# A change to a kernel

A Trainium2 kernel in Tile for eight cores. Each change is traced through the code before it is run; then its result is given, and at the end why.

## The inputs

From the reference program:

~~~python
kernel_name = 'mk_prb_d1_jaxref_r4_da2450'
~~~

The reference program's inputs, by name, type and shape, before any split over the cores:

~~~text
L0_attn_x: bfloat16 [32, 512, 256]
L0_attn_Wq: bfloat16 [256, 256]
L0_attn_bq: bfloat16 [256]
L0_attn_Wk: bfloat16 [256, 256]
L0_attn_bk: bfloat16 [256]
L0_attn_Wv: bfloat16 [256, 256]
L0_attn_bv: bfloat16 [256]
L0_attn_Wp: bfloat16 [256, 256]
L0_attn_bp: bfloat16 [256]
L0_attn_Wo: bfloat16 [256, 256]
L0_attn_bo: bfloat16 [256]
L0_attn_u: bfloat16 [1, 16, 1, 16]
L0_attn_v: bfloat16 [1, 16, 1, 16]
L0_ffn_gate_w: bfloat16 [256, 8]
L0_ffn_w1: bfloat16 [8, 256, 1024]
L0_ffn_w2: bfloat16 [8, 1024, 256]
~~~

## The kernel

This version passes the check below. Parts that the changes do not touch are left out, as marked.

~~~python
import numpy as np
import ml_dtypes
import concourse.bass as bass
from concourse import mybir
BF = mybir.dt.bfloat16
F32 = mybir.dt.float32
U16 = mybir.dt.uint16
I32 = mybir.dt.int32
ACTF = mybir.ActivationFunctionType
ALU = mybir.AluOpType
AX = mybir.AxisListType
NF = 44
KHI = 33
NR = 2 * NF - 1
NP = 88
EPS = 1e-5
SAFE = 70.0
def input_shard_spec():
    return {"L0_attn_x": (("core_a", "core_b", "hbm"), None, None)}
def _tables():
    idx = np.arange(128.0)
    w = 10000.0 ** (-2 * idx / 256)
    fr = np.concatenate([np.linspace(0, w[KHI], NF - KHI), w[:KHI]])
    mm = np.arange(512.0)
    E = np.concatenate([np.sin(mm[:, None] * w), np.cos(mm[:, None] * w)], 1)
    m = mm - 255.5
    B = np.concatenate([np.cos(m[:, None] * fr), np.sin(m[:, None] * fr[1:])], 1)
    M = np.linalg.lstsq(B, E, rcond=1e-13)[0]
    def tab(a):
        a = a[:, None] * fr
        return np.concatenate([np.cos(a), np.sin(a[:, 1:])], 1).T
    j = np.arange(512.0)
    EL = np.zeros((96, 512))
    EU = np.zeros((96, 512))
# ... lines 35 to 39 left out
    CS = np.zeros((96, 2, 512))
# ... lines 41 to 44 left out
    MX = np.zeros((256, 194))
# ... lines 46 to 50 left out
    BPI = np.zeros((1, 194))
# ... lines 52 to 54 left out
def _bf(a):
    return np.ascontiguousarray(a).astype(ml_dtypes.bfloat16)
def kernel(tc, ins, outs):
    nc = tc.nc
    PS = bass.MemoryType.PSUM
    DR = bass.MemoryType.DRAM
# ... lines 61 to 65 left out
    iota = np.tile(np.arange(128.0)[None], (128, 1))
# ... lines 67 to 80 left out
    O_ID, O_IO, O_HM = 0, 128, 256
    O_BP = 4 * 194
# ... lines 83 to 86 left out
    etab_np[0:96] = np.concatenate([EL[:, None], EU[:, None], CS], 1)
    mask_np = np.ascontiguousarray((p[:, None] > p[None, :126] + 1).astype(np.uint16))
    c16_d = nc.inline_tensor(_bf(c16_np), name="c16")
    mxc_d = nc.inline_tensor(_bf(mxc_np), name="mxc")
    c32_d = nc.inline_tensor(np.ascontiguousarray(c32_np), name="c32")
    pe_d = nc.inline_tensor(_bf(ET_np.reshape(2, 128, 512).transpose(1, 0, 2)), name="posenc")
    zr_d = nc.inline_tensor(_bf(np.zeros((32, 4 * 514))), name="zrows")
    et_d = nc.inline_tensor(_bf(etab_np), name="etab")
    mk_d = nc.inline_tensor(mask_np, name="umask")
    vec, act, pool, pe, sp = nc.vector, nc.scalar, nc.gpsimd, nc.tensor, nc.sync
    with (
        tc.tile_pool(name="keep", bufs=1) as keep,
        tc.tile_pool(name="dram", bufs=1, space=DR) as dram,
    ):
        c32 = keep.tile([128, 132], F32, name="c32t")
        act.dma_start(out=c32[:], in_=c32_d[:])
        c16 = keep.tile([128, c16_np.shape[1]], BF, name="c16t")
        act.dma_start(out=c16[:], in_=c16_d[:])
        idb = c16[:, O_ID:O_ID + 128]
        iot = c16[:, O_IO:O_IO + 128]
        id32 = c32[:, 0:128]
        def wload(name, n, eng):
            t = keep.tile([128, 2, n], BF, name=name.lower() + "_w")
            eng.dma_start(out=t[:], in_=ins["L0_" + name].rearrange("(c p) n -> p c n", p=128))
            return t
        gw = wload("ffn_gate_w", 8, act)
        cols_b = keep.tile([128, 5, 2], BF, name="cols_b")
        for i, nm in enumerate(["attn_bq", "attn_bk", "attn_bv"]):
            pool.dma_start(out=cols_b[:, i, :], in_=ins["L0_" + nm].rearrange("(c p) -> p c", p=128))
        for i, nm in enumerate(["attn_u", "attn_v"]):
            pool.dma_start(out=cols_b[:, 3 + i, :],
                           in_=ins["L0_" + nm].rearrange("a h b q -> (a h b q)").rearrange("(c p) -> p c", p=128))
        NG = 16
        KL = [keep.tile([128, 4, 512], BF, name=f"KL{i}") for i in range(2)]
        KU = [keep.tile([128, 4, 512], BF, name=f"KU{i}") for i in range(2)]
        GP = [keep.tile([128, 2, 4, 514], BF, name=f"GP{i}") for i in range(2)]
        GX = [GP[i // 2][:, i % 2] for i in range(4)]
        GX += [keep.tile([128, 4, 514], BF, name=f"GX{i}")[:] for i in range(4, NG)]
        xn = keep.tile([128, 16, 256], BF, name="xn")
        qvT = keep.tile([128, 2, 2048], BF, name="qvT")
        V = keep.tile([128, 16, 16, 17], BF, name="V")
        EV = keep.tile([128, 16, 16, 17], BF, name="EV")
        nk = keep.tile([128, 16, 16], F32, name="nk")
        flag = keep.tile([1, 1], I32, name="flag")
        E = keep.tile([128, 16, 16], BF, name="E")
        scl = keep.tile([128, 16, 16], F32, name="scl")
        h2 = keep.tile([128, 4, 8, 256], BF, name="h2")
        pT = keep.tile([128, 4, 4, 8], F32, name="pT")
        pTb = keep.tile([128, 4, 4, 8], BF, name="pTb")
        posT = keep.tile([128, 4, 32], F32, name="posT")
        sdc = keep.tile([128, 16, 16], F32, name="sdc")
        ATz = keep.tile([128, 2, 2, 192], BF, name="ATz")
        bo_r = keep.tile([1, 256], BF, name="bo_r")
        ones = keep.tile([128, 128], BF, name="ones")
        vec.memset(ones[:], 1.0)
        nm_d = dram.tile([16, 2048], BF, name="nm_d")
        qu_d = dram.tile([256, 2048], BF, name="qu_d")
        k_d = dram.tile([256, 2048], BF, name="k_d")
        pos_d = dram.tile([32, 512], BF, name="pos_d")
        y_d = [dram.tile([512, 256], BF, name=f"y_d{b}") for b in range(3)]
        r_d = [dram.tile([8, 128 * 1024], BF, name=f"r_d{b}") for b in range(3)]
        with (
            tc.tile_pool(name="pro", bufs=1) as pro,
            tc.tile_pool(name="prt", bufs=3) as prt,
            tc.tile_pool(name="pps", bufs=3, space=PS) as pps,
            tc.tile_pool(name="pps1", bufs=1, space=PS) as pps1,
        ):
            x_sb = pro.tile([128, 16, 256], BF, name="x_sb")
# ... lines 155 to 162 left out
            brow = keep.tile([1, 2, 256], BF, name="brow")
            sp.dma_start(out=brow[:, 0, :], in_=ins["L0_attn_bp"].rearrange("(a n) -> a n", a=1))
            sp.dma_start(out=brow[:, 1, :], in_=ins["L0_attn_bo"].rearrange("(a n) -> a n", a=1))
            umask = keep.tile([128, 126], U16, name="umask_t")
            sp.dma_start(out=umask[:], in_=mk_d[:])
            cst = keep.tile([96, 2, 512], BF, name="cst")
            sp.dma_start(out=cst[:], in_=et_d[0:96, 2:4, :])
            warm = pro.tile([128, 1], F32, name="warm")
            act.activation(warm[:], ones[:, 0:1], ACTF.Exp)
            mxc = pro.tile([128, mxc_np.shape[1]], BF, name="mxc_t")
            sp.dma_start(out=mxc[:], in_=mxc_d[:])
            mhalf = pro.tile([128, 16], F32, name="mhalf")
            pool.memset(mhalf[:], -0.5)
            mv = pro.tile([128, 16, 2], F32, name="mv")
            rstd = pro.tile([128, 16], F32, name="rstd")
            xT = pro.tile([128, 2, 2048], BF, name="xT")
            xnT = pro.tile([128, 2, 2048], BF, name="xnT")
            ET = mybir.EngineType
            man = tc.manual_schedule(engines={ET.DVE, ET.Pool, ET.PE, ET.Activation, ET.SP})
            man.__enter__()
            cols = pro.tile([128, 5, 2], F32, name="cols")
            pool.tensor_copy(cols[:], cols_b[:])
            bqu = pro.tile([128, 2], F32, name="bqu")
            bqv = keep.tile([128, 2], F32, name="bqv")
            pool.tensor_tensor(bqu[:], cols[:, 0, :], cols[:, 3, :], op=ALU.add)
            pool.tensor_tensor(bqv[:], cols[:, 4, :], cols[:, 3, :], op=ALU.subtract)
            def flip(src, dst, b):
                for d in range(2):
                    tp = pps.tile([128, 512], BF, name="tp", tag="tp", bufs=2)
                    for t in range(4):
                        pe.transpose(tp[:, t * 128:(t + 1) * 128],
                                     src[:, 4 * b + t, d * 128:(d + 1) * 128], idb)
                    act.copy(dst[:, d, b * 512:(b + 1) * 512], tp[:])
            gs = pps1.tile([128, 8], F32, name="gs", tag="m2")
            for d in range(2):
                pe.matmul(gs[:], ones[:], gw[:, d, :], start=(d == 0), stop=(d == 1))
            gss = pro.tile([128, 8], F32, name="gss")
            act.copy(gss[:], gs[:])
            zp = pps1.tile([128, 16, 8], F32, name="zp", tag="m1")
            for b in range(4):
                for t in range(4 * b, 4 * b + 4):
                    st = prt.tile([128, 6], F32, name="st")
# ... lines 205 to 215 left out
            z = pro.tile([128, 16, 8], F32, name="z")
# ... lines 217 to 221 left out
            zm = pro.tile([128, 16], F32, name="zm")
# ... lines 223 to 225 left out
            zs = pro.tile([128, 16], F32, name="zs")
            vec.tensor_reduce(zs[:], z[:], axis=AX.X, op=ALU.add)
            zr = pro.tile([128, 16], F32, name="zr")
# ... lines 229 to 242 left out
            ptp = pps1.tile([32, 512], F32, name="ptp", tag="m3")
            for t in range(4):
                pe.transpose(ptp[:, t * 128:(t + 1) * 128], pT[:, t].rearrange("p b e -> p (b e)"), id32)
            pr = pro.tile([32, 512], F32, name="pr")
            act.copy(pr[:], ptp[:])
            one_r = pro.tile([32, 512], F32, name="one_r")
            pool.memset(one_r[:], 1.0)
            quT = qvT
            kT = pro.tile([128, 2, 2048], BF, name="kT")
            def project(c):
                cs = slice(c * 512, (c + 1) * 512)
                flip(xn, xnT, c)
                for hf in range(2):
                    hs = slice(hf * 128, (hf + 1) * 128)
                    pq = pps.tile([128, 512], F32, name="pq", tag="pq")
                    for d in range(2):
                        pe.matmul(pq[:], wq[:, d, hs], xnT[:, d, cs], start=(d == 0), stop=(d == 1))
                    act.activation(quT[:, hf, cs], pq[:], ACTF.Identity, bias=bqu[:, hf:hf + 1])
                    pk = pps.tile([128, 512], F32, name="pk", tag="pq")
                    for d in range(2):
                        pe.matmul(pk[:], wk[:, d, hs], xnT[:, d, cs], start=(d == 0), stop=(d == 1))
                    act.activation(kT[:, hf, cs], pk[:], ACTF.Identity, bias=cols[:, 1, hf:hf + 1])
                    sp.dma_start(out=qu_d[hs, cs], in_=quT[:, hf, cs])
                    sp.dma_start(out=k_d[hs, cs], in_=kT[:, hf, cs])
                for t in range(4 * c, 4 * c + 4, 2):
                    pv = pps.tile([128, 2, 256], F32, name="pv", tag="pq")
                    for k in range(2):
                        for d in range(2):
                            pe.matmul(pv[:, k, :], xnT[:, d, (t + k) * 128:(t + k + 1) * 128], wv[:, d, :],
                                      start=(d == 0), stop=(d == 1))
                    act.copy(V[:, t:t + 2, :, 0:16], pv[:].rearrange("p k (h q) -> p k h q", q=16))
            def head_sums(dst, sq):
                for t in range(16):
                    for hf in range(2):
                        pe.matmul(dst[:, t, 8 * hf:8 * hf + 8], sq[:, hf, t * 128:(t + 1) * 128],
                                  c16[:, O_HM + 24 * hf:O_HM + 24 * hf + 8], start=True, stop=True)
            def pos_proj():
                at_f = pro.tile([128, 2, 193], F32, name="at_f")
                for hf in range(2):
                    pa = pps1.tile([128, 194], F32, name="pa", tag="m2")
                    n = 0
                    for d in range(2):
                        for lo in range(2):
                            o = (d * 2 + lo) * 194
                            pe.matmul(pa[:], wp[:, d, hf * 128:(hf + 1) * 128], mxc[:, o:o + 194],
                                      start=(n == 0), stop=False)
                            n += 1
                    pe.matmul(pa[:], brow[0:1, 0, hf * 128:(hf + 1) * 128], mxc[0:1, O_BP:O_BP + 194],
                              start=False, stop=True)
                    act.copy(at_f[:, hf, :], pa[:, 0:193])
                    for par in range(2):
                        pool.tensor_scalar(ATz[:, hf, par, :], at_f[:, hf, 0:192], c32[:, 128 + par:129 + par], None,
                                           op0=ALU.mult)
                pb = pps1.tile([1, 256], F32, name="pb", tag="m2")
                for d in range(2):
                    pe.matmul(pb[:], cols_b[:, 2, d:d + 1], wo[:, d, :], start=(d == 0), stop=False)
                pe.matmul(pb[:], ones[0:1, 0:1], brow[0:1, 1, :], start=False, stop=True)
                act.copy(bo_r[:], pb[:])
            pos_proj()
            for c in range(4):
                for t in range(4 * c, 4 * c + 4):
                    (vec if c == 0 else pool).tensor_scalar(xn[:, t, :], x_sb[:, t, :], mv[:, t, 0:1],
                                                            rstd[:, t:t + 1], op0=ALU.subtract, op1=ALU.mult)
                project(c)
            pool.memset(V[:, :, :, 16:17], 1.0)
            sp.dma_start(out=EV[0:127], in_=V[1:128])
            sp.dma_start(out=EV[127:128, 0:15], in_=V[0:1, 1:16])
            sp.dma_start(out=EV[127:128, 15:16], in_=V[0:1, 15:16])
            wk_a = pro.tile([32, 512], F32, name="wk_a")
            m8 = None
            for r in range(16):
                src = ptp if r == 0 else wk_a
                m8 = prt.tile([32, 8], F32, name="m8")
                vec.max(m8[:], src[:])
                if r < 15:
                    vec.match_replace(wk_a[:], m8[:], src[:], -1.0)
            prd = xT
            pool.memset(prd[:, :, 2047:2048], 0.0)
            psn = pps1.tile([128, 16, 16], F32, name="psn", tag="m1")
            for c in range(4):
                lo, hi = max(512 * c - 1, 0), 512 * c + 511
                for hf in range(2):
                    pool.tensor_tensor(prd[:, hf, lo:hi], quT[:, hf, lo:hi], kT[:, hf, lo + 1:hi + 1], op=ALU.mult)
            for hf in range(2):
                act.activation(xnT[:, hf, :], kT[:, hf, :], ACTF.Square)
            nkp = pps1.tile([128, 16, 16], F32, name="nkp", tag="m2")
            thr = m8[:, 7:8]
            gt = pro.tile([32, 512], F32, name="gt")
            cnt = pro.tile([32, 1], F32, name="cnt")
            vec.tensor_scalar(gt[:], pr[:], thr, 0.0, op0=ALU.is_gt, op1=ALU.add, accum_out=cnt[:])
            eq = pro.tile([32, 512], F32, name="eq")
            vec.tensor_scalar(eq[:], pr[:], thr, None, op0=ALU.is_equal)
            need = pro.tile([32, 1], F32, name="need")
            vec.tensor_scalar(need[:], cnt[:], -1.0, 128.0, op0=ALU.mult, op1=ALU.add)
            ce = pro.tile([32, 512], F32, name="ce")
            vec.tensor_tensor_scan(ce[:], one_r[:], eq[:], 0.0, op0=ALU.mult, op1=ALU.add)
            vec.scalar_tensor_tensor(ce[:], ce[:], need[:], eq[:], op0=ALU.is_le, op1=ALU.mult)
            vec.tensor_tensor(gt[:], gt[:], ce[:], op=ALU.add)
            vec.tensor_tensor_scan(ce[:], one_r[:], gt[:], 0.0, op0=ALU.mult, op1=ALU.add)
            posb = pro.tile([32, 512], BF, name="posb")
            vec.tensor_tensor(posb[:], ce[:], gt[:], op=ALU.mult)
            sp.dma_start(out=pos_d[:], in_=posb[:])
            ptt = pps1.tile([128, 4, 32], BF, name="ptt", tag="m3")
            for t in range(4):
                pe.transpose(ptt[:, t, :], posb[:, t * 128:(t + 1) * 128], idb[0:32, 0:32])
            vec.tensor_copy(posT[:], ptt[:])
            for t in range(16):
# ... lines 350 to 361 left out
        with (
            tc.tile_pool(name="at", bufs=2) as at,
            tc.tile_pool(name="psG", bufs=2, space=PS) as psG,
        ):
            steps = [(b, hg, hh) for b in range(4) for hg in range(4) for hh in range(4)]
            N = len(steps)
            state = {}
            def load_q(g):
                b, hg = divmod(g, 4)
                gx = GX[g % NG]
                qsrc = qu_d[hg * 64:hg * 64 + 64, b * 512:(b + 1) * 512].rearrange("(h q) t -> q h t", q=16)
                sp.dma_start(out=gx[96:112, :, 0:512], in_=qsrc)
                sp.dma_start(out=gx[112:128, :, 1:513], in_=qsrc)
            def load_k(g):
                b, hg = divmod(g, 4)
                ksrc = k_d[hg * 64:hg * 64 + 64, b * 512:(b + 1) * 512].rearrange("(h q) t -> q h t", q=16)
                sp.dma_start(out=KL[g % 2][96:112, :, :], in_=ksrc)
                sp.dma_start(out=KU[g % 2][112:128, :, :], in_=ksrc)
            def unit_mm(u):
                g, j = divmod(u, 4)
                b, hg = divmod(g, 4)
                if j == 0:
                    load_q(g)
                pr_, wch = divmod(j, 2)
                if wch == 0:
                    state["tt"] = [state["fs"].tile([NP, 2, 512], BF, name=f"tt{i}", tag=f"tt{i}", bufs=3) for i in range(2)]
                gas = []
                for i in range(2):
                    h = hg * 4 + pr_ + 2 * i
                    hf, r0, par = h // 8, 32 * ((h % 8) // 2), h % 2
                    state["gn"] = state.get("gn", 0) + 1
                    ga = (psG if state["gn"] % 3 else state["fga"]).tile([96, 512], F32, name="ga", tag="ga")
                    pe.matmul(ga[:], ATz[r0:r0 + 32, hf, par, wch * 96:wch * 96 + 96],
                              qvT[r0:r0 + 32, hf, b * 512:(b + 1) * 512], start=True, stop=True)
                    gas.append(ga)
                state["ga"] = gas
            def unit_mul(u, i):
                wch = u % 2
                vec.tensor_tensor(state["tt"][i][:, wch, :], state["ga"][i][0:NP, :], cst[0:NP, wch, :], op=ALU.mult)
            def unit_adds(u):
                g, j = divmod(u, 4)
                pr_ = j // 2
                def one(i, tt):
                    pool.tensor_tensor(GX[g % NG][0:NP, pr_ + 2 * i, 0:512], tt[:, 0, :], tt[:, 1, :], op=ALU.add)
                return [lambda i=i, tt=state["tt"][i]: one(i, tt) for i in range(2)]
            def unit(u):
                unit_mm(u)
                unit_mul(u, 0)
                unit_mul(u, 1)
                if u % 2 == 1:
                    for f in unit_adds(u):
                        f()
            stores, late = [], []
            def super_exp():
                vec.tensor_scalar(scl[:], sdc[:], 240.0, None, op0=ALU.min)
                act.activation(E[:], scl[:], ACTF.Exp, scale=0.25)
                E4 = E[:].rearrange("p (b t) h -> p b t h", t=4)[:, :, 3, :]
                vec.tensor_scalar(E4, E4, c32[:, 131:132], None, op0=ALU.mult)
            NU = 64
            def row_max():
                with (
                    tc.tile_pool(name="rm", bufs=2) as rm,
                    tc.tile_pool(name="rm1", bufs=1) as rm1,
                    tc.tile_pool(name="psR", bufs=2, space=PS) as psR,
                ):
                    neg = rm1.tile([128, 16, 16], F32, name="neg")
                    for g in range(16):
                        b, hg = divmod(g, 4)
                        ksrc = k_d[hg * 64:hg * 64 + 64, b * 512:(b + 1) * 512].rearrange("(h q) t -> q h t", q=16)
                        sp.dma_start(out=KL[1][96:112, :, :], in_=ksrc)
                        sp.dma_start(out=KU[1][112:128, :, :], in_=ksrc)
                        for hh in range(4):
                            for s in range(4):
                                mm = []
                                for j, kk in enumerate((KL[1], KU[1])):
                                    ps = psR.tile([128, 512], F32, name=f"r{j}")
                                    pe.matmul(ps[:], GX[g][:, hh, 128 * s + j:128 * s + j + 128], kk[:, hh, :],
                                              start=True, stop=True)
                                    sb = rm.tile([128, 512], F32, name=f"rs{j}")
                                    act.copy(sb[:], ps[:])
                                    pool.affine_select(sb[:], sb[:], [[-1 if j == 0 else 1, 512]], ALU.is_ge, -1e30,
                                                       base=128 * s if j == 0 else -128 * s - 2,
                                                       channel_multiplier=1 if j == 0 else -1)
                                    m = rm.tile([128, 1], F32, name=f"rm{j}")
                                    vec.tensor_reduce(m[:], sb[:], axis=AX.X, op=ALU.max)
                                    mm.append(m)
                                vec.tensor_tensor(mm[0][:], mm[0][:], mm[1][:], op=ALU.max)
                                vec.tensor_scalar(neg[:, 4 * b + s, 4 * hg + hh:4 * hg + hh + 1], mm[0][:], -1.0, None,
                                                  op0=ALU.mult)
                    sdm = rm1.tile([128, 16, 16], F32, name="sdm")
                    vec.tensor_scalar(sdm[:], sdc[:], -1.0, None, op0=ALU.mult)
                    for b in range(4):
                        pool.affine_select(sdm[:, 4 * b + 3, :], sdm[:, 4 * b + 3, :], [[0, 16]], ALU.not_equal, 1e30,
                                           base=-127, channel_multiplier=1)
                    negb = rm1.tile([128, 16, 16], BF, name="negb")
                    vec.tensor_tensor(negb[:], neg[:], sdm[:], op=ALU.min)
                    vec.tensor_tensor(sdc[:], sdc[:], negb[:], op=ALU.add)
                    super_exp()
                    nrow = rm1.tile([16, 2048], BF, name="nrow")
                    for t in range(16):
                        ps = psR.tile([16, 128], BF, name="rt")
                        pe.transpose(ps[:], negb[:, t, :], idb)
                        act.copy(nrow[:, t * 128:(t + 1) * 128], ps[:])
                    sp.dma_start(out=nm_d[:], in_=nrow[:])
                    for g in range(16):
                        b, hg = divmod(g, 4)
                        src = nm_d[4 * hg:4 * hg + 4, b * 512:(b + 1) * 512].rearrange("(a h) t -> a h t", a=1)
                        sp.dma_start(out=GX[g][NP:NP + 1, :, 0:512], in_=src)
                        sp.dma_start(out=GX[g][NP + 1:NP + 2, :, 1:513], in_=src)
            with (
                tc.tile_pool(name="fw", bufs=2) as fw,
                tc.tile_pool(name="fs", bufs=1) as fs,
                tc.tile_pool(name="fga", bufs=1, space=PS) as fga,
                tc.tile_pool(name="fph", bufs=3, space=PS) as fph,
                tc.tile_pool(name="fpo", bufs=2, space=PS) as fpo,
                            ):
                def weights(e):
                    w1 = fw.tile([128, 2, 1024], BF, name="w1")
                    sp.dma_start(out=w1[:], in_=ins["L0_ffn_w1"][e].rearrange("(c p) n -> p c n", p=128))
                    w2 = fw.tile([128, 8, 256], BF, name="w2")
                    sp.dma_start(out=w2[:], in_=ins["L0_ffn_w2"][e].rearrange("(c p) n -> p c n", p=128))
                    return w1, w2
                def sel_tile(e):
                    return fs.tile([128, 4, 4, 128], BF, name=f"sel{e % 2}")
                def sel_op(e, sel, i, eng=vec):
                    b, t = divmod(i, 4)
                    eng.tensor_scalar(sel[:, b, t, :], iot, posT[:, t, 8 * b + e:8 * b + e + 1], None,
                                      op0=ALU.is_equal)
# ... lines 490 to 492 left out
                def go():
                    if todo_u:
                        unit(todo_u.pop(0))
                    for _ in range(2):
                        if todo_s:
                            clk[1] += 1
                            todo_s.pop(0)(pool if clk[1] % 4 == 0 else vec)
                def tick(dt):
                    clk[0] += dt
                    if clk[0] >= GAP:
                        clk[0] -= GAP
                        go()
                GAP = 1.27
                def gather(sel, xi, d):
                    px = fpo.tile([128, 512], F32, name="px", tag="po")
                    for b in range(4):
                        for t in range(4):
                            pe.matmul(px[:, b * 128:(b + 1) * 128], xn[:, 4 * b + t, d * 128:(d + 1) * 128],
                                      sel[:, b, t, :], start=(t == 0), stop=(t == 3))
                        tick(0.26)
                    act.copy(xi[:, d, :], px[:])
                def gates(e, sel):
                    pg = fpo.tile([128, 4], F32, name="pg", tag="po")
                    for b in range(4):
                        for t in range(4):
                            pe.matmul(pg[:, b:b + 1], sel[:, b, t, :], pTb[:, t, b, e:e + 1],
                                      start=(t == 0), stop=(t == 3))
                    g = at.tile([128, 4], F32, name="g")
                    vec.tensor_copy(g[:], pg[:])
                    return g
                def bound_squares(c, hf):
                    if c == 0 and hf == 0:
                        state["sqq"] = fs.tile([128, 2, 2048], BF, name="sqq")
                    if True:
                        act.activation(state["sqq"][:, hf, c * 512:(c + 1) * 512], qvT[:, hf, c * 512:(c + 1) * 512],
                                       ACTF.Square)
                def bound_heads():
                    nq = fpo.tile([128, 16, 16], F32, name="nq", tag="po")
                    sq = state["sqq"]
                    for t in range(16):
                        for hf in range(2):
                            pe.matmul(nq[:, t, 8 * hf:8 * hf + 8], sq[:, hf, t * 128:(t + 1) * 128],
                                      c16[:, O_HM + 24 * hf:O_HM + 24 * hf + 8], start=True, stop=True)
                    mx3 = state["mx3"] = fs.tile([128, 3], F32, name="mx3")
                    vec.tensor_reduce(mx3[:, 0:1], nq[:].rearrange("p a h -> p (a h)"), axis=AX.X, op=ALU.max)
                    vec.tensor_reduce(mx3[:, 1:2], nk[:].rearrange("p a h -> p (a h)"), axis=AX.X, op=ALU.max)
                def bound_pos(k):
                    if k == 0:
                        state["pe"] = fs.tile([128, 2, 512], BF, name="pe_t")
                        sp.dma_start(out=state["pe"][:], in_=pe_d[:])
                        state["psq"] = fs.tile([128, 4, 256], F32, name="psq")
                        state["pn"] = fs.tile([128, 64], F32, name="pn")
                        return
                    pp = fpo.tile([128, 2, 256], F32, name="pp", tag="po")
# ... lines 547 to 556 left out
                def bound_flag(k):
                    mx3 = state["mx3"]
                    if k == 0:
                        dsq = fs.tile([128, 2], BF, name="dsq")
# ... lines 561 to 563 left out
                    if k == 1:
                        t3 = fpo.tile([3, 128], F32, name="t3", tag="po")
                        pe.transpose(t3[:], mx3[:], id32)
                        m3 = state["m3"] = fs.tile([3, 1], F32, name="m3")
                        vec.tensor_reduce(m3[:], t3[:], axis=AX.X, op=ALU.max)
                    if k == 2:
                        m3, dsq = state["m3"], state["dsq"]
                        t1 = fpo.tile([1, 32], F32, name="t1", tag="po")
# ... lines 572 to 575 left out
                        v = fs.tile([1, 8], F32, name="v")
# ... lines 577 to 584 left out
                def experts():
# ... lines 586 to 590 left out
                    xi = fs.tile([128, 2, 512], BF, name="xi")
# ... lines 592 to 597 left out
                    for e in range(8):
                        w1, w2 = w
                        more = e < 7
                        if more:
                            w = weights(e + 1)
                            xi2 = fs.tile([128, 2, 512], BF, name="xi")
                        hid = fs.tile([128, 8, 512], BF, name="hid")
# ... lines 605 to 609 left out
                        for f in range(8):
                            ph = fph.tile([128, 512], F32, name="ph")
# ... lines 612 to 626 left out
                        for b in range(0, 4, 2):
                            pp, tg = (fpo, "po") if more else (psG, "ga")
                            po = pp.tile([128, 2, 256], F32, name="po", tag=tg)
                            for k in range(2):
                                for f in range(8):
                                    pe.matmul(po[:, k, :], hid[:, f, (b + k) * 128:(b + k + 1) * 128], w2[:, f, :],
                                              start=(f == 0), stop=(f == 7))
                                    if more and f % 4 == 3:
                                        tick(0.52)
                            if not more:
                                late.append((b, po, g))
                                continue
                            for k in range(2):
                                act.activation(h2[:, b + k, e, :], po[:, k, :], ACTF.Copy, scale=g[:, b + k:b + k + 1])
                            if b == 0:
                                gather(sels[e + 1], xi2, 1)
# ... lines 643 to 655 left out
                ET = mybir.EngineType
# ... lines 657 to 662 left out
            with (
                tc.tile_pool(name="rc", bufs=1) as rc,
                tc.tile_pool(name="psS", bufs=4, space=PS) as psS,
                tc.tile_pool(name="psU", bufs=1, space=PS) as psU,
                tc.tile_pool(name="psA", bufs=1, space=PS) as psA,
            ):
                every = [GP[k][:].rearrange("p a h c -> p (a h c)")[:, 0:4096]
                         .rearrange("p (r t d) -> p r t d", r=8, t=2) for k in range(2)]
                PT = [rc.tile([128, 8 + 2048], BF, name=f"PT{i}") for i in range(3)]
                for i in range(3):
                    vec.memset(PT[i][:, 0:8], 0.0)
                xr = rc.tile([128, 16, 256], BF, name="xr")
                def stage_u(n):
                    b, hg, hh = steps[n]
                    if hh == 0 and n + 4 < N:
                        load_k(n // 4 + 1)
                    ku, gx = KU[(n // 4) % 2], GX[(n // 4) % NG]
                    U = psU.tile([128, 4, 126], F32, name="U", tag="U")
                    for t in range(4):
                        c = 128 * t
                        pe.matmul(U[:, t, :], ku[:, hh, c:c + 128], gx[:, hh, c + 1:c + 127], start=True, stop=True)
                    state["U", n] = U
                def stage_s(n):
                    b, hg, hh = steps[n]
                    kl, ku, gx = KL[(n // 4) % 2], KU[(n // 4) % 2], GX[(n // 4) % NG]
                    stage_u(n)
                    U = state.pop(("U", n))
                    pt = PT[n % 3]
                    for t in range(4):
                        c = 128 * t
                        S = psS.tile([128, 512], F32, name="S", tag="S")
                        if t > 0:
                            pe.matmul(S[:, 0:c], ku[:, hh, c:c + 128], gx[:, hh, 1:c + 1], start=True, stop=False,
                                      skip_group_check=True)
                        pe.matmul(S[:, c:512], kl[:, hh, c:c + 128], gx[:, hh, c:512], start=(t == 0), stop=True,
                                  skip_group_check=True)
                        vec.copy_predicated(S[:, c:c + 126], umask[:], U[:, t, :])
                        act.activation(pt[:, 8 + 512 * t:8 + 512 * t + 512], S[:], ACTF.Exp, scale=0.25)
                    pa = pt[:, 7:7 + 129]
                    dg = bass.AP(pa.tensor, pa.offset, [list(pa.ap[0]), [640, 4], [1, 129]])
                    pool.affine_select(dg, dg, [[0, 4], [1, 129]], ALU.not_equal, 0.0, base=0, channel_multiplier=-1)
                def stage_o(n):
                    b, hg, hh = steps[n]
                    h = hg * 4 + hh
                    pt = PT[n % 3]
                    if hh == 0:
                        av = state["av"] = psA.tile([128, 4, 4, 17], F32, name="av", tag="av")
                        for s in range(4):
                            pe.matmul(av[:, s], idb, EV[:, 4 * b + s, 4 * hg:4 * hg + 4, :],
                                      start=(s == 0), stop=False, skip_group_check=True)
                    av = state["av"]
                    for t in range(4):
                        for s in range(4):
                            o = 8 + 512 * t + 128 * s
                            pe.matmul(av[:, s, hh, :], pt[:, o:o + 128], V[:, 4 * b + t, h, :],
                                      start=False, stop=(t == 3), skip_group_check=True)
                    if hh == 3:
                        if hg == 0:
                            state["ctx", b] = rc.tile([128, 4, 256], BF, name="ctx", bufs=2)
                        ctx = state["ctx", b]
                        rec = at.tile([128, 4, 4], F32, name="rec")
                        vec.reciprocal(rec[:], av[:, :, :, 16])
                        vec.tensor_tensor(
                            ctx[:, :, hg * 64:hg * 64 + 64].rearrange("p s (h q) -> p s h q", q=16),
                            av[:, :, :, 0:16], rec[:].unsqueeze(3).broadcast_to([128, 4, 4, 16]), op=ALU.mult)
                def prep_sel(b):
                    pbc = rc.tile([128, 8, 512], BF, name="pbc", bufs=1)
                    sp.dma_start(out=pbc[:], in_=pos_d[8 * b:8 * b + 8, :].rearrange("(a e) t -> a e t", a=1)
                                 .broadcast_to([128, 8, 512]))
                    state["pbc"] = pbc
                def part_sel(k):
                    if k == 0:
                        state["selT"] = rc.tile([128, 8, 512], BF, name="selT", bufs=1)
                    vec.tensor_scalar(state["selT"][:, 2 * k:2 * k + 2, :], state["pbc"][:, 2 * k:2 * k + 2, :],
                                      c32[:, 130:131], None, op0=ALU.is_equal)
                def out_t(b, hf):
                    if hf == 0:
                        state["cT"] = rc.tile([128, 2, 512], BF, name="cT", bufs=1)
                    ctx, cT = state["ctx", b], state["cT"]
                    tp = psG.tile([128, 512], BF, name="tpc", tag="ga")
                    for s in range(4):
                        pe.transpose(tp[:, s * 128:(s + 1) * 128], ctx[:, s, hf * 128:(hf + 1) * 128], idb)
                    act.copy(cT[:, hf, :], tp[:])
                def out_s(b, s):
                    if s == 0:
                        state["y"] = rc.tile([128, 4, 256], BF, name="y", bufs=1)
                    po = psG.tile([128, 256], F32, name="po2", tag="ga")
                    cT = state["cT"]
                    for hf in range(2):
                        pe.matmul(po[:], cT[:, hf, s * 128:(s + 1) * 128], wo[:, hf, :], start=(hf == 0),
                                  stop=(hf == 1))
                    vec.tensor_tensor(state["y"][:, s, :], po[:], state["y0", b][:, s, :], op=ALU.add)
                def pre_a(b, s):
                    if s == 0:
                        state["y0", b] = rc.tile([128, 4, 256], F32, name="y0", bufs=2)
                    po = state["po"] = psG.tile([128, 256], F32, name="po2", tag="ga")
                    pe.matmul(po[:], ones[0:1, :], bo_r[:], start=True, stop=False)
                    for e in range(4):
                        pe.matmul(po[:], state["selT"][:, e, s * 128:(s + 1) * 128], h2[:, b, e, :], start=False,
                                  stop=False)
                def pre_b(b, s):
                    po = state["po"]
                    for e in range(4, 8):
                        pe.matmul(po[:], state["selT"][:, e, s * 128:(s + 1) * 128], h2[:, b, e, :], start=False,
                                  stop=(e == 7))
                    vec.tensor_tensor(state["y0", b][:, s, :], po[:], xr[:, 4 * b + s, :], op=ALU.add)
                def send(b):
                    y = state["y"]
                    if b < 3:
                        sp.dma_start(out=y_d[b][:].rearrange("(t p) d -> p t d", p=128), in_=y[:])
                        with tc.collective(replica_groups=[list(range(8))], shared_outs=[r_d[b][:]], sems=1) as cc:
                            (recv,) = cc.sems
                            inc = cc.remote_dma_broadcast_einops(
                                r_d[b][:].flatten(), y_d[b][:].flatten(), remote_sem=recv, repeat="R c -> S (R c)")
                            cc.wait_inc(recv, inc, acquire=[r_d[b][:]])
                        stores.extend(
                            lambda r=r: sp.dma_start(out=out[4 * r + b].flatten().rearrange("(p c) -> p c", p=16),
                                                     in_=r_d[b][r].rearrange("(p c) -> p c", p=16))
                            for r in range(8))
                        return
                    with tc.collective(replica_groups=[list(range(8))], shared_outs=[every[0], every[1]],
                                       sems=2) as cc:
                        for k in range(2):
                            cc.remote_dma_broadcast_einops(
                                every[k].rearrange("p r t d -> p r (t d)"),
                                y[:, 2 * k:2 * k + 2, :].rearrange("p t d -> p (t d)"),
                                remote_sem=cc.sems[k], repeat="R p f -> S p R f")
                        for k in range(2):
                            cc.wait_inc(cc.sems[k], 16, acquire=[every[k]])
                    ov = out.rearrange("(r b) (k t p) d -> b k p r t d", b=4, k=2, p=128)
                    for k in range(2):
                        for r in range(8):
                            (sp if r % 2 else act).dma_start(out=ov[b][k][:, r], in_=every[k][:, r])
                ET = mybir.EngineType
                with tc.manual_schedule(engines={ET.PE, ET.DVE, ET.Activation, ET.Pool, ET.SP}):
                    def ev_part(t, eng):
                        eng.tensor_tensor(EV[:, t], EV[:, t], E[:, t, :].unsqueeze(2).broadcast_to([128, 16, 17]),
                                          op=ALU.mult)
                    for n in range(N):
                        stage_s(n)
                        if n < 2:
                            ev_part(2 * n, vec)
                            ev_part(2 * n + 1, vec)
                        if n == 0:
                            prep_sel(0)
                            for b in range(4):
                                sp.dma_start(out=xr[:, 4 * b:4 * b + 4, :],
                                             in_=xin_d[b].rearrange("(t p) d -> p t d", p=128))
                        if 2 <= n < 4:
                            b, po, g = late.pop(0)
                            for k in range(2):
                                vec.tensor_scalar(h2[:, b + k, 7, :], po[:, k, :], g[:, b + k:b + k + 1], None,
                                                  op0=ALU.mult)
                        if n > 1:
                            stage_o(n - 2)
                        b, k = divmod(n, 16)
                        for _ in range(2 if b == 3 else 1):
                            if stores and (k >= 11 or k < 4):
                                stores.pop(0)()
                        if 8 <= k < 12 and b < 3:
                            ev_part(4 * b + k - 4, pool)
                        if 4 <= k < 8:
                            part_sel(k - 4)
                        if b > 0 and k == 2:
                            out_t(b - 1, 1)
                        if b > 0 and k in (3, 4):
                            out_s(b - 1, 2 * k - 6)
                            out_s(b - 1, 2 * k - 5)
                        if b > 0 and k == 5:
                            send(b - 1)
                        if 8 <= k:
                            (pre_b if k % 2 else pre_a)(b, (k - 8) // 2)
                        if k == 15:
                            out_t(b, 0)
                            if b < 3:
# ... lines 838 to 844 left out
                    while stores:
                        stores.pop(0)()
~~~

## The check

Each version is built for the chip and then run in the instruction-level simulator with its race detector on. The run must end, and the outputs must be finite and agree with the reference within bounds. A version can fail by a data race, a semaphore race, a deadlock, NaN or inf, wrong values, a read of memory that it has not written, or a refusal by the build. The simulator fills memory that was never written with NaN and refuses most reads of bytes that still belong to an earlier tile. Tile gives a tile its slot at its first write; tiles of one tag take their slots in the order in which the code first writes them, while other ready work may be reordered; a deadlock over slots is found when the kernel is built.

## Change 1, to the kernel above

~~~diff
--- before.py
+++ after.py
@@ -137,6 +137,7 @@
         sdc = keep.tile([128, 16, 16], F32, name="sdc")
         ATz = keep.tile([128, 2, 2, 192], BF, name="ATz")
         bo_r = keep.tile([1, 256], BF, name="bo_r")
+        bo_bc = keep.tile([128, 256], F32, name="bo_bc")
         ones = keep.tile([128, 128], BF, name="ones")
         vec.memset(ones[:], 1.0)
         nm_d = dram.tile([16, 2048], BF, name="nm_d")
@@ -298,6 +299,9 @@
                     pe.matmul(pb[:], cols_b[:, 2, d:d + 1], wo[:, d, :], start=(d == 0), stop=False)
                 pe.matmul(pb[:], ones[0:1, 0:1], brow[0:1, 1, :], start=False, stop=True)
                 act.copy(bo_r[:], pb[:])
+                pbb = pps1.tile([128, 256], F32, name="pbb", tag="m2")
+                pe.matmul(pbb[:], ones[0:1, :], bo_r[:], start=True, stop=True)
+                act.copy(bo_bc[:], pbb[:])
             pos_proj()
             for c in range(4):
                 for t in range(4 * c, 4 * c + 4):
@@ -413,10 +417,10 @@
                         f()
             stores, late = [], []
             def super_exp():
-                vec.tensor_scalar(scl[:], sdc[:], 240.0, None, op0=ALU.min)
+                pool.tensor_scalar(scl[:], sdc[:], 240.0, None, op0=ALU.min)
                 act.activation(E[:], scl[:], ACTF.Exp, scale=0.25)
                 E4 = E[:].rearrange("p (b t) h -> p b t h", t=4)[:, :, 3, :]
-                vec.tensor_scalar(E4, E4, c32[:, 131:132], None, op0=ALU.mult)
+                pool.tensor_scalar(E4, E4, c32[:, 131:132], None, op0=ALU.mult)
             NU = 64
             def row_max():
                 with (
@@ -671,7 +675,7 @@
                 PT = [rc.tile([128, 8 + 2048], BF, name=f"PT{i}") for i in range(3)]
                 for i in range(3):
                     vec.memset(PT[i][:, 0:8], 0.0)
-                xr = rc.tile([128, 16, 256], BF, name="xr")
+                xr = rc.tile([128, 16, 256], F32, name="xr")
                 def stage_u(n):
                     b, hg, hh = steps[n]
                     if hh == 0 and n + 4 < N:
@@ -707,24 +711,24 @@
                     pt = PT[n % 3]
                     if hh == 0:
                         av = state["av"] = psA.tile([128, 4, 4, 17], F32, name="av", tag="av")
-                        for s in range(4):
-                            pe.matmul(av[:, s], idb, EV[:, 4 * b + s, 4 * hg:4 * hg + 4, :],
-                                      start=(s == 0), stop=False, skip_group_check=True)
                     av = state["av"]
                     for t in range(4):
                         for s in range(4):
                             o = 8 + 512 * t + 128 * s
                             pe.matmul(av[:, s, hh, :], pt[:, o:o + 128], V[:, 4 * b + t, h, :],
-                                      start=False, stop=(t == 3), skip_group_check=True)
+                                      start=(hh == 0 and t == 0 and s == 0), stop=(t == 3),
+                                      skip_group_check=True)
                     if hh == 3:
                         if hg == 0:
                             state["ctx", b] = rc.tile([128, 4, 256], BF, name="ctx", bufs=2)
                         ctx = state["ctx", b]
                         rec = at.tile([128, 4, 4], F32, name="rec")
-                        vec.reciprocal(rec[:], av[:, :, :, 16])
+                        avs = at.tile([128, 4, 4, 17], F32, name="avs")
+                        vec.tensor_tensor(avs[:], av[:], EV[:, 4 * b:4 * b + 4, 4 * hg:4 * hg + 4, :], op=ALU.add)
+                        vec.reciprocal(rec[:], avs[:, :, :, 16])
                         vec.tensor_tensor(
                             ctx[:, :, hg * 64:hg * 64 + 64].rearrange("p s (h q) -> p s h q", q=16),
-                            av[:, :, :, 0:16], rec[:].unsqueeze(3).broadcast_to([128, 4, 4, 16]), op=ALU.mult)
+                            avs[:, :, :, 0:16], rec[:].unsqueeze(3).broadcast_to([128, 4, 4, 16]), op=ALU.mult)
                 def prep_sel(b):
                     pbc = rc.tile([128, 8, 512], BF, name="pbc", bufs=1)
                     sp.dma_start(out=pbc[:], in_=pos_d[8 * b:8 * b + 8, :].rearrange("(a e) t -> a e t", a=1)
@@ -752,20 +756,17 @@
                         pe.matmul(po[:], cT[:, hf, s * 128:(s + 1) * 128], wo[:, hf, :], start=(hf == 0),
                                   stop=(hf == 1))
                     vec.tensor_tensor(state["y"][:, s, :], po[:], state["y0", b][:, s, :], op=ALU.add)
-                def pre_a(b, s):
-                    if s == 0:
+                def pre_mm(b, i):
+                    s, x = divmod(i, 8)
+                    if i == 0:
                         state["y0", b] = rc.tile([128, 4, 256], F32, name="y0", bufs=2)
-                    po = state["po"] = psG.tile([128, 256], F32, name="po2", tag="ga")
-                    pe.matmul(po[:], ones[0:1, :], bo_r[:], start=True, stop=False)
-                    for e in range(4):
-                        pe.matmul(po[:], state["selT"][:, e, s * 128:(s + 1) * 128], h2[:, b, e, :], start=False,
-                                  stop=False)
-                def pre_b(b, s):
+                    if x == 0:
+                        state["po"] = psG.tile([128, 256], F32, name="po2", tag="ga")
                     po = state["po"]
-                    for e in range(4, 8):
-                        pe.matmul(po[:], state["selT"][:, e, s * 128:(s + 1) * 128], h2[:, b, e, :], start=False,
-                                  stop=(e == 7))
-                    vec.tensor_tensor(state["y0", b][:, s, :], po[:], xr[:, 4 * b + s, :], op=ALU.add)
+                    pe.matmul(po[:], state["selT"][:, x, s * 128:(s + 1) * 128], h2[:, b, x, :], start=(x == 0),
+                              stop=(x == 7))
+                    if x == 7:
+                        vec.tensor_tensor(state["y0", b][:, s, :], po[:], xr[:, 4 * b + s, :], op=ALU.add)
                 def send(b):
                     y = state["y"]
                     if b < 3:
@@ -805,9 +806,13 @@
                             ev_part(2 * n + 1, vec)
                         if n == 0:
                             prep_sel(0)
+                            xb = rc.tile([128, 16, 256], BF, name="xb")
                             for b in range(4):
-                                sp.dma_start(out=xr[:, 4 * b:4 * b + 4, :],
+                                sp.dma_start(out=xb[:, 4 * b:4 * b + 4, :],
                                              in_=xin_d[b].rearrange("(t p) d -> p t d", p=128))
+                        if 2 <= n < 6:
+                            pool.tensor_tensor(xr[:, 4 * n - 8:4 * n - 4, :], xb[:, 4 * n - 8:4 * n - 4, :],
+                                               bo_bc[:].unsqueeze(1).broadcast_to([128, 4, 256]), op=ALU.add)
                         if 2 <= n < 4:
                             b, po, g = late.pop(0)
                             for k in range(2):
@@ -821,8 +826,10 @@
                                 stores.pop(0)()
                         if 8 <= k < 12 and b < 3:
                             ev_part(4 * b + k - 4, pool)
-                        if 4 <= k < 8:
+                        if b == 0 and 4 <= k < 8:
                             part_sel(k - 4)
+                        if b > 0 and 1 <= k < 5:
+                            part_sel(k - 1)
                         if b > 0 and k == 2:
                             out_t(b - 1, 1)
                         if b > 0 and k in (3, 4):
@@ -830,8 +837,12 @@
                             out_s(b - 1, 2 * k - 5)
                         if b > 0 and k == 5:
                             send(b - 1)
-                        if 8 <= k:
-                            (pre_b if k % 2 else pre_a)(b, (k - 8) // 2)
+                        if k == 0:
+                            todo_p = list(range(32))
+                        if k >= (5 if b else 8):
+                            for _ in range(3 if b else 4):
+                                if todo_p:
+                                    pre_mm(b, todo_p.pop(0))
                         if k == 15:
                             out_t(b, 0)
                             if b < 3:
~~~

### Trace

1. Hunks in order.
 - `bo_bc`: new F32 [128, 256] in `keep`.
 - `pos_proj`: new PSUM tile `pbb` (pps1, tag "m2"), one matmul, one `act.copy`.
 - `super_exp`: two tensor_scalar ops move from `vec` to `pool`.
 - `xr`: BF to F32, same shape.
 - `stage_o`: the identity matmuls of EV go; `start` moves to the first P·V matmul; new `avs` F32 [128, 4, 4, 17] in `at` (bufs=2).
 - `pre_a`/`pre_b` become `pre_mm(b, i)`, 32 matmuls per b, psG tag "ga".
 - Loop: new `xb` BF [128, 16, 256] in `rc`; the loads go there; four pool adds fill `xr` at n = 2..5.
 - `part_sel` moves to k = 1..4 for b > 0; `todo_p` drives `pre_mm`.

2. `pbb`: are the tag and operands in order? Tag "m2" has bufs=1. `pb` is read by `act.copy(bo_r[:], pb[:])`, and `pbb` is first written after that by `pe.matmul(pbb[:], ones[0:1, :], bo_r[:], ...)`, which needs that copy anyway. 256 F32 are 1 KiB, inside a bank. K = 1, with both operands starting at partition 0. `nkp` takes m2 later, after `act.copy(bo_bc[:], pbb[:])`. Closed.

3. `super_exp` on Pool: `sdc`, `scl`, `E` and `c32` are all `keep` tiles in SBUF, so the Trainium skill's ban on GpSimd in PSUM is not touched. The chain is Pool min, ACT Exp, Pool scale, then `ev_part`. The skill's GpSimd page warns that one core may run ahead of another, but each element stays on its own partition, and the cross-engine edges ACT to Pool and Pool to `vec` get waits from Tile. Closed.

4. `av` without the seed: does one `start` serve sixteen regions? `av` holds 272 F32 = 1088 B, one bank. At hh=0, t=0, s=0 the matmul has `start=True`; the Trainium skill's PSUM page says this clears the written bits of the whole bank on the written quadrants. Then s=1..3 at t=0 overwrite, and t=1..3 add. For hh=1, t=0, `start=False` meets clear bits in its own 17 columns and overwrites. At hh=3 all 272 columns are written before `vec.tensor_tensor(avs[:], av[:], EV[...])`. The next hg's `av` reuses the bufs=1 slot only after that read. Shapes agree: EV slice [128, 4, 4, 17]. One PSUM input only. The sum is the former seed plus P·V. Closed.

5. EV readiness: b=0 needs t = 0..3. `ev_part(2*n)` and `ev_part(2*n+1)` at n = 0, 1 give these; the first read is in stage_o(3), at n = 5. For b=1, t = 4..7 are scaled at n = 8..11, and the read comes at n = 21. The last, t = 15, is scaled at n = 43 and read from n = 53. Closed.

6. `xr` and `xb`: at n=2 the pool add fills 0:4, at n=5 it fills 12:16, all before `pre_mm(0, 7)`, at n = 9. `xb` is loaded by four DMAs at n = 0. `bo_bc` broadcast [128, 4, 256] matches. So the bias enters once, in place of the removed ones-row matmul. Closed for values; the space is taken in step 9.

7. `pre_mm` schedule: b=0 gives 4 per k over k = 8..15, 32 in all. b>0 gives 3 per k over k = 5..15, capacity 33, so 32 are done at k=15. The middle trip k=7 runs i = 6, 7, 8: i=7 stops and adds into `y0`, i=8 opens the next `po`. Tag "ga" has two slots. Can an open `po` block `out_t` or `out_s`? `out_t(b-1, 1)` is at k=2 and `out_s` at k=3, 4, before k=5, while `out_t(b, 0)` at k=15 follows i=31. The two `late` tiles leave at n = 2, 3, before n = 8. No cycle appears.

8. `selT` (bufs=1): for b>0, `part_sel(0)` at k=1 follows the last reads at k=15 of the previous b; `part_sel(3)` at k=4 precedes the first matmul at k=5. The refill of `pbc` for b>0 is in omitted lines. `y0` has two buffers and `out_s(b-1)` reads its own before a third is taken. Closed for what is printed.

9. SBUF space: do +8192 for `xr`, +8192 for `xb`, +1024 for `bo_bc` and +2176 for `avs` fit? Growth is 19584 B per partition. The Trainium skill's SBUF page gives 224 KiB active less 16 KiB of DMA scratch, about 208 KiB = 212992 B.
 `keep`, printed tiles only, before:
 - c32 528, gw 32, cols_b 20: 580.
 - KL and KU 16384: 16964. GP 16448: 33412. GX 12 × 4112 = 49344: 82756.
 - xn and qvT 16384: 99140. V and EV 17408: 116548.
 - nk 1024, flag 4, E 512, scl 1024: 119112. h2 16384: 135496.
 - pT 512, pTb 256, posT 512, sdc 1024: 137800. ATz 1536, bo_r 512, ones 256: 140104.
 - brow 1024, umask 252, cst 2048, bqv 8: 143436.
 With `bo_bc`: 144460.
 `at`: rec 128, g 32, avs 2176: 2336.
 `rc`: PT 3 × 4112 = 12336, xr 16384, xb 8192, ctx 4096, pbc 8192, selT 8192, cT 2048, y 2048, y0 8192: 69680.
 Total 216476 B, which is 3484 B over 212992, before `c16` (at least 576 B, since O_HM + 32 = 288 columns are read) and before the projection weights.

10. Do those weights add or can anything be dropped? `wload` allocates in `keep`, at 1024 B for a 256-column weight; `wo` is read in `out_s`, so it is live here. Their allocation lines are omitted; five such weights would put the total near 222 KB. Nothing relieves it: the `fw` and `fs` pools are already closed in this phase, and each name in `rc` has its own tag and slots. `xb` and `xr` are separate tags, and `xb` is not released into another tag's slots.

11. Would the version before have fitted on the same count? 216476 − 19584 = 196892, plus about 5.7 KB for c16 and five weights gives about 202.6 KB, under 212992. That agrees with the kernel passing. In the experts phase, the printed sizes of `fs` and `fw` come to about 61.7 KB, and with `keep` about 211 KB, also just under. There, `bo_bc` and `avs` alone add 3.2 KB and probably cross the line too, though `experts` is partly omitted.

12. Weighing: the new dataflow orders and computes correctly in every printed place. The space does not: F32 `xr` beside a separate `xb` takes the attention phase over the usable SBUF on printed tiles alone. That is met at the build, before any execution. The remaining doubt is the exact limit the builder applies, as the total would still lie under the full 224 KiB. The forecast is a refusal for lack of SBUF space.

Verdict before the run: the build refuses it (chance of passing: 23 in 100).

### Result

The version was refused by the build.

~~~text
ValueError: Not enough space for pool "fs" with 44.375 kb per partition, max_allocated=0 in MemoryType.SB. There was 42.625 kb per partition left
Pool allocated at kernel.py:536
~~~

## Trying a fix

Step 11 found it: `bo_bc` and two `avs` slots add 3.125 kb, leaving 42.625 for the 44.375 of "fs". Step 9's excess in `rc` would follow. The repair moves `avs` into `rc` and drops `xb` and F32 `xr`; Pool adds the bias into `y0`.

~~~diff
--- before.py
+++ after.py
@@ -676,5 +676,5 @@
                 for i in range(3):
                     vec.memset(PT[i][:, 0:8], 0.0)
-                xr = rc.tile([128, 16, 256], F32, name="xr")
+                xr = rc.tile([128, 16, 256], BF, name="xr")
                 def stage_u(n):
                     b, hg, hh = steps[n]
@@ -724,5 +724,5 @@
                         ctx = state["ctx", b]
                         rec = at.tile([128, 4, 4], F32, name="rec")
-                        avs = at.tile([128, 4, 4, 17], F32, name="avs")
+                        avs = rc.tile([128, 4, 4, 17], F32, name="avs", bufs=2)
                         vec.tensor_tensor(avs[:], av[:], EV[:, 4 * b:4 * b + 4, 4 * hg:4 * hg + 4, :], op=ALU.add)
                         vec.reciprocal(rec[:], avs[:, :, :, 16])
@@ -761,4 +761,6 @@
                     if i == 0:
                         state["y0", b] = rc.tile([128, 4, 256], F32, name="y0", bufs=2)
+                        pool.tensor_tensor(state["y0", b][:], xr[:, 4 * b:4 * b + 4, :],
+                                           bo_bc[:].unsqueeze(1).broadcast_to([128, 4, 256]), op=ALU.add)
                     if x == 0:
                         state["po"] = psG.tile([128, 256], F32, name="po2", tag="ga")
@@ -767,5 +769,5 @@
                               stop=(x == 7))
                     if x == 7:
-                        vec.tensor_tensor(state["y0", b][:, s, :], po[:], xr[:, 4 * b + s, :], op=ALU.add)
+                        vec.tensor_tensor(state["y0", b][:, s, :], po[:], state["y0", b][:, s, :], op=ALU.add)
                 def send(b):
                     y = state["y"]
@@ -807,11 +809,7 @@
                         if n == 0:
                             prep_sel(0)
-                            xb = rc.tile([128, 16, 256], BF, name="xb")
                             for b in range(4):
-                                sp.dma_start(out=xb[:, 4 * b:4 * b + 4, :],
+                                sp.dma_start(out=xr[:, 4 * b:4 * b + 4, :],
                                              in_=xin_d[b].rearrange("(t p) d -> p t d", p=128))
-                        if 2 <= n < 6:
-                            pool.tensor_tensor(xr[:, 4 * n - 8:4 * n - 4, :], xb[:, 4 * n - 8:4 * n - 4, :],
-                                               bo_bc[:].unsqueeze(1).broadcast_to([128, 4, 256]), op=ALU.add)
                         if 2 <= n < 4:
                             b, po, g = late.pop(0)
~~~

Moving `avs` returns 2.125 kb, so "fs" finds 44.75 kb for its 44.375: only 0.375 kb spare. Once `fw` and "fs" close, about 60.75 kb remain; printed `rc` tiles now need 55472 B, or 54.2 kb. The sum in `y0` stays F32, and its slot was last read by `out_s(b - 2)`. The risks are tiles in left-out lines and a second fault hidden until now in the new matmul order; both look small. Chance of passing: 86 in 100.

The patched version passed the check.

The run confirms that the space now suffices in every phase; the patched version was not run on a chip. The patch cures the fault for the check. It gives up F32 `xr` and the early sums at n = 2..5: each block's Pool add now starts at i = 0, and the first DVE add into `y0` waits for it. Whether `rc` alone would have been refused was not tested.

## Why change 1 failed

The rule comes from the message: a pool must fit in what the pools still open around it leave. `keep` and `at` outlive the experts phase, so their new tiles count there although only the attention phase reads `avs`. Before the change 1408 B were spare. `avs`, 2 × 1088 = 2176 B, exceeds that by 768 B; `bo_bc`, 1024 B, alone fits.

On a chip. The build refuses this version, so no program exists and nothing reaches a chip.

The trace in hindsight. The verdict was right, but its leading cause was not the reported one: step 12 blamed the attention phase, "F32 `xr` beside a separate `xb`". Step 11 named the experts phase, which the build reported, as probable, and its "add 3.2 KB" holds: 3200 B.

The totals of steps 10 and 11 leaned on left-out lines for the weights; the message settles the doubt without them. Its remainder also makes step 9's excess in `rc` likely, though not run: 43648 B plus the 16384 B of the printed `fw` tiles give 60032 B for 69680 B of printed tiles. The patched version needs 55472 B printed, against 62208 B.

To carry over. When a change adds a tile under a new tag to a pool that stays open across several phases, multiply its bytes by the tag's `bufs` (the pool's, unless the tile call gives its own) and add them up in every phase opened inside, not only the one that uses the tile.
